# A change to a kernel

A Trainium2 kernel in raw Bass. Each change is traced through the code before it is run; then its result is given, and at the end why.

## The inputs

From the reference program:

~~~python
kernel_name = 'mk_macaron_d1_jaxref_r8_fa618f'
_drawn_inputs = setup_inputs
def setup_inputs(seed: int=0):
    np.random.seed(seed)
    _w = jnp.asarray
    def _L0_attn_setup():
        import jax, jax.numpy as jnp
        import numpy as np
        EMBED_DIM = 128
        NUM_HEADS = 16
        HEAD_DIM = EMBED_DIM // NUM_HEADS
        KERNEL_SIZE = 64
        B, L = (2, 256)
        key = jax.random.key(seed)
        ks = jax.random.split(key, 6)
        x = jax.random.normal(ks[0], (B, L, EMBED_DIM), dtype=jnp.float32)
        qkv_w = jax.random.normal(ks[1], (EMBED_DIM, 3 * EMBED_DIM), dtype=jnp.float32) / np.sqrt(EMBED_DIM)
        qkv_b = jnp.zeros((3 * EMBED_DIM,), dtype=jnp.float32)
        out_w = jax.random.normal(ks[2], (EMBED_DIM, EMBED_DIM), dtype=jnp.float32) / np.sqrt(EMBED_DIM)
        out_b = jnp.zeros((EMBED_DIM,), dtype=jnp.float32)
        proj = jax.random.normal(ks[3], (NUM_HEADS, HEAD_DIM, KERNEL_SIZE), dtype=jnp.float32) / np.sqrt(HEAD_DIM)
        return {'x': x, 'qkv_w': qkv_w, 'qkv_b': qkv_b, 'out_w': out_w, 'out_b': out_b, 'proj': proj}
    _L0_attn_in = _L0_attn_setup()
    def _L0_ffn_setup():
        import jax, jax.numpy as jnp
        import numpy as np
        B, S, D, F, E = (8, 128, 128, 512, 8)
        EPS = 1e-05
        key = jax.random.key(seed)
        ks = jax.random.split(key, 4)
        s = 0.02
        return {'input_features': jax.random.normal(ks[0], (B, S, D), jnp.float32), 'centroids': jax.random.normal(ks[1], (E, D), jnp.float32) * 0.1, 'ln_g': jnp.ones((E, D), jnp.float32), 'ln_b': jnp.zeros((E, D), jnp.float32), 'w1': jax.random.normal(ks[2], (E, D, F), jnp.float32) * s, 'b1': jnp.zeros((E, F), jnp.float32), 'w2': jax.random.normal(ks[3], (E, F, D), jnp.float32) * s, 'b2': jnp.zeros((E, D), jnp.float32)}
    _L0_ffn_in = _L0_ffn_setup()
    _d = {'L0_attn_x': _L0_attn_in['x'], 'L0_attn_qkv_w': _L0_attn_in['qkv_w'], 'L0_attn_qkv_b': _L0_attn_in['qkv_b'], 'L0_attn_out_w': _L0_attn_in['out_w'], 'L0_attn_out_b': _L0_attn_in['out_b'], 'L0_attn_proj': _L0_attn_in['proj'], 'L0_ffn_centroids': _L0_ffn_in['centroids'], 'L0_ffn_ln_g': _L0_ffn_in['ln_g'], 'L0_ffn_ln_b': _L0_ffn_in['ln_b'], 'L0_ffn_w1': _L0_ffn_in['w1'], 'L0_ffn_b1': _L0_ffn_in['b1'], 'L0_ffn_w2': _L0_ffn_in['w2'], 'L0_ffn_b2': _L0_ffn_in['b2']}
    _x0 = _d['L0_attn_x']
    _d['L0_attn_x'] = jax.random.normal(jax.random.fold_in(jax.random.key(seed), 1), (2, 1024, 128), dtype=_x0.dtype)
    del _x0
    return _d
def setup_inputs(seed=0):
    import zlib
    import numpy as np
    out = dict(_drawn_inputs(seed))
    spreads = {'L0_attn_qkv_b': (0.0, 0.1),
     'L0_attn_out_b': (0.0, 0.1),
     'L0_ffn_ln_g': (1.0, 0.6),
     'L0_ffn_ln_b': (0.0, 2.0),
     'L0_ffn_b1': (0.0, 0.558),
     'L0_ffn_b2': (0.0, 0.1)}
    factors = {}
    for name, (base, spread) in spreads.items():
        noise = np.random.default_rng([zlib.crc32(name.encode()), seed]).standard_normal(out[name].shape)
        drawn = base * np.exp(spread * noise) if base else spread * noise
        out[name] = jnp.asarray(drawn.astype(out[name].dtype))
    for name, factor in factors.items():
        out[name] = (out[name] * factor).astype(out[name].dtype)
    return out
~~~

## The kernel

This version passes the check below. Parts that the changes do not touch are left out, as marked.

~~~python
from contextlib import ExitStack
import concourse.bass as bass
from concourse import mybir
# ... lines 4 to 9 stand in the diff
LN_EPS = 1e-5
DEN_EPS = 1e-6
class FfnSignals:
    def __init__(self, sem, n):
        self.stats1 = sem(f"stats1_{n}")
        self.aggr1 = sem(f"aggr1_{n}")
# ... lines 16 to 26 stand in the diff
        self.gate = sem(f"gate_{n}")
        self.route = sem(f"route_{n}")
# ... lines 29 to 38 stand in the diff
        self.relu_act = sem(f"relu_act_{n}")
        self.relu_dve = sem(f"relu_dve_{n}")
        self.down = sem(f"down_{n}")
        self.rows_out = sem(f"rows_out_{n}")
        self.mixed = sem(f"mixed_{n}")
# ... lines 44 to 49 stand in the diff
    E, _, F = w1.shape
# ... lines 51 to 71 stand in the diff
            return ctx.enter_context(nc.sbuf_tensor(name, shape, dt))
        def sem(name):
            return ctx.enter_context(nc.semaphore(name))
        psum = ctx.enter_context(nc.psum_tensor("psum", [P, 8, 512], F32))
        ident = sb("ident", [P, P])
# ... lines 77 to 88 stand in the diff
        qkv_sb = sb("qkv_sb", [P, 3 * D])
        v_bias = sb("v_bias", [P, D])
        outw_sb = sb("outw_sb", [P, D])
        out_bias = sb("out_bias", [P, D])
        proj_sb = sb("proj_sb", [P, M])
        proj_wide = sb("proj_wide", [P, H, M])
        w_turned = sb("w_turned", [P, 2, P])
        w_feat = sb("w_feat", [P, 2, H * M])
        b_feat = sb("b_feat", [P, PAIRS, 2])
        x = sb("x", [P, NT + NB, D])
        f = sb("f", [P, NT, D])
        xn = sb("xn", [P, NT, D])
# ... lines 101 to 111 stand in the diff
        alpha = sb("alpha", [P, NT])
        is_best = sb("is_best", [P, NT, E])
        ranked = sb("ranked", [P, NT, E])
        best_rank = sb("best_rank", [P, NT])
        onehot = sb("onehot", [P, E, NT])
        n_e = sb("n_e", [P, E])
        over = sb("over", [P, E, NT])
# ... lines 119 to 124 left out
        offset = sb("offset", [P, E, NT])
        rank_at = sb("rank_at", [P, E, NT])
# ... lines 127 to 132 stand in the diff
        owner = sb("owner", [P, NS + 1], I32)
        rows_in = sb("rows_in", [P, 4, D])
        rec = sb("rec", [P, 4, REC])
        lnT = sb("lnT", [P, 2, P])
        hid = sb("hid", [P, 2, FC, P])
        rows_out = sb("rows_out", [P, 4, D])
        xa = sb("xa", [P, NB, D])
        xaT = sb("xaT", [P, NB, P])
        qT = sb("qT", [P, PAIRS, NB * P])
        kT = sb("kT", [P, PAIRS, NB * P])
        f_turned = qT[:, :, :].rearrange("p r t -> p (r t)")[:, 0:NT * P].rearrange("p (t q) -> p t q", q=P)
        v_raw = sb("v_raw", [P, NB, D])
        v_pair = sb("v_pair", [P, GROUPS, NB, PAIRS, 32])
# ... lines 146 to 151 stand in the diff
        heads_out = sb("heads_out", [P, PAIRS, 2, HD])
        heads_T = sb("heads_T", [P, P])
        proj_out = sb("proj_out", [P, D])
        stateT = sb("stateT", [P, 2, P])
        state = sb("state", [P, PAIRS, 32])
        x_loaded = [sem(f"x_loaded{q}") for q in range(NT // NB)]
# ... lines 158 to 165 stand in the diff
        cols_ready = sem("cols_ready")
        records_ready = sem("records_ready")
        wide_ready = sem("wide_ready")
        w_turned_psum = sem("w_turned_psum")
        w_turned_sb = sem("w_turned_sb")
# ... lines 171 to 177 stand in the diff
        wide_done = sem("wide_done")
# ... lines 179 to 198 left out
        def ring(o):
            return (1 + o) % 4
        def ring_value(i, o):
            return i * 4 + (12 + 16 * ((o + 1) // 4))
        def early(i, o, n):
            return isinstance(i, int) and i + o < n
        LOOP_FROM, LOOP_TO = 5, NS - 2
# ... lines 206 to 213 left out
        def _(sp):
            for q in range(NT // NB):
# ... lines 216 to 250 stand in the diff
                        sp.dma_start(out.rearrange("b (t p) d -> p (b t) d", p=P)[:, q * NB:(q + 1) * NB, :],
                                     x[:, q * NB:(q + 1) * NB, :]).then_inc(out_stored, 16)
# ... lines 253 to 259 stand in the diff
            nc.gpsimd.memset(eps_col[:, :], LN_EPS).then_inc(filled, 1)
            pool.wait_ge(filled, 6)
            nc.gpsimd.affine_select(out=ident[:, :], in_=ident[:, :], compare_op=ALU.not_equal, fill=1.0, base=0,
                                    pattern=[[-1, P]], channel_multiplier=1).then_inc(consts, 1)
            nc.gpsimd.affine_select(out=before[:, :], in_=before[:, :], compare_op=ALU.is_gt, fill=0.0, base=0,
                                    pattern=[[1, P]], channel_multiplier=-1).then_inc(consts, 1)
            nc.gpsimd.affine_select(out=causal[:, :], in_=causal[:, :], compare_op=ALU.is_ge, fill=0.0, base=0,
                                    pattern=[[1, P]], channel_multiplier=-1).then_inc(consts, 1)
            nc.gpsimd.iota(first_rank[:, :], pattern=[[-1, E]], base=E, channel_multiplier=0,
                           allow_small_or_imprecise_dtypes=True).then_inc(consts, 1)
            nc.gpsimd.iota(tile_edges[:, :], pattern=[[P, NT]], base=0, channel_multiplier=0,
# ... lines 271 to 279 stand in the diff
            nc.gpsimd.memset(v_pair[:, :, :, :, :], 0.0).then_inc(filled, 1)
# ... lines 281 to 287 left out
            nc.gpsimd.tensor_copy(records[:, :, B1:B1 + FC],
                                  cols[:, R_B1:R_B1 + E * FC].rearrange("p (e c) -> p e c", c=FC)
                                  ).then_inc(records_ready, 1)
# ... lines 291 to 294 left out
            for n in range(2):
                s = ffn[n]
                if n == 1:
                    with pool.Fori(0, B) as b:
                        for g in range(GROUPS):
# ... lines 300 to 302 left out
                            for k in range(NB):
                                nc.gpsimd.tensor_tensor(
                                    v_pair[:, g, k, :, 0:18].rearrange("p r (a d) -> p r a d", a=2)[:, :, :, 0:HD],
                                    src[:, k], bias, ALU.add).then_inc(v_ready, 1)
                                flat = v_head[:, g, k, :, :, :].rearrange("p r a w -> p r (a w)")
# ... lines 308 to 346 stand in the diff
                          ).then_inc(small_loaded, 16)
# ... lines 348 to 352 left out
            act.dma_start(records[:, :, W1:W1 + F], w1.rearrange("e d f -> d e f")).then_inc(experts_loaded, 16)
            act.dma_start(qkv_sb[:, :], qkv_w).then_inc(attn_loaded, 16)
            act.dma_start(proj_sb[:, :], proj.rearrange("h d m -> (h d) m")).then_inc(attn_loaded, 16)
            for c in range(FC):
                act.dma_start(records[:, :, W2 + c * D:W2 + (c + 1) * D],
                              w2[:, c * P:(c + 1) * P, :].rearrange("e p d -> p e d")).then_inc(experts_loaded, 16)
            act.dma_start(records[:, :, B2:B2 + D],
                          b2.rearrange("(o e) d -> o e d", o=1).broadcast_to([P, E, D])).then_inc(experts_loaded, 16)
            act.dma_start(v_bias[:, :], qkv_b.rearrange("(a d) -> a d", d=D)[2:3, :].broadcast_to([P, D])
                          ).then_inc(attn_loaded, 16)
            act.dma_start(outw_sb[:, :], out_w).then_inc(attn_loaded, 16)
            act.dma_start(out_bias[:, :], out_b.rearrange("(a d) -> a d", a=1).broadcast_to([P, D])
                          ).then_inc(attn_loaded, 16)
            def deviation(out_ap, var_ap, signal):
                nc.scalar.activation(out_ap, var_ap, ACT.Sqrt, bias=eps_col[:, 0:1]).then_inc(signal, 1)
            def blocks(q):
                return slice(q * NB, (q + 1) * NB)
# ... lines 370 to 395 stand in the diff
                    act.wait_ge(s.up, 2 * (i + o) + 1)
                    for c in range(FC // 2):
                        nc.scalar.activation(hid[:, par, c, :], psum[:, 4 + 2 * par, c * P:(c + 1) * P], ACT.Relu,
                                             bias=rec[:, ring(o), B1 + c:B1 + c + 1]).then_inc(s.relu_act, 1)
# ... lines 400 to 414 stand in the diff
                with act.Fori(LOOP_FROM, LOOP_TO - 3, 4) as i:
                    for o in range(4):
                        fetch(i, o + 2)
# ... lines 418 to 422 left out
                act.wait_ge(a_aggr, AGGR)
                deviation(dev[:, 0:NB], mv1[:, 1, 0:NB], a_dev)
                act.wait_ge(wide_done, 1)
                nc.scalar.activation(xaT[:, :, :], psum[:, 0, :], ACT.Copy).then_inc(wide_read, 1)
# ... lines 427 to 467 left out
        def _(pe):
# ... lines 469 to 473 left out
            for n in range(2):
                s = ffn[n]
                for q in range(NT // NB + 1):
                    if q < NT // NB:
                        pe.wait_ge(s.norm1, NB * (q + 1))
                        if q >= 2:
                            pe.wait_ge(s.f_turned_sb, q - 1)
                        for t in range(NB):
                            last = turn(q % 2, t * P, f[:, q * NB + t, :])
                        last.then_inc(s.f_turned, 1)
                    if q > 0:
# ... lines 485 to 487 left out
                        for t in range((q - 1) * NB, q * NB):
                            last = nc.tensor.matmul(psum[:, 2, t * E:(t + 1) * E], f_turned[:, t, :],
# ... lines 490 to 495 stand in the diff
                    last.then_inc(w_turned_psum, 1)
                    pe.wait_ge(w_turned_sb, 1)
                    pe.wait_ge(wide_ready, 1)
                    wide_flat = proj_wide[:, :, :].rearrange("p h m -> p (h m)")
                    for j in range(4):
                        nc.tensor.matmul(psum[:, 4 + j, :], w_turned[:, j // 2, :],
                                         wide_flat[:, (j % 2) * 512:(j % 2 + 1) * 512], start=True, stop=True
                                         ).then_inc(w_feat_psum, 1)
                    for r in range(PAIRS):
# ... lines 505 to 517 stand in the diff
                def up(i, o, par):
                    pe.wait_ge(s.inputs, i + (o + 1))
                    for c in range(FC):
                        last = nc.tensor.matmul(psum[:, 4 + 2 * par + c // 2, (c % 2) * P:(c % 2 + 1) * P],
                                                rec[:, ring(o), W1 + c * P:W1 + (c + 1) * P], lnT[:, par, :],
                                                start=True, stop=True)
                        if c % 2:
                            last.then_inc(s.up, 1)
                def down(i, o, par):
                    pe.wait_ge(s.relu_act, 2 * (i + o) + 2)
                    pe.wait_ge(s.relu_dve, 2 * (i + o) + 2)
                    for c in range(FC):
                        last = nc.tensor.matmul(psum[:, 2 + par, 0:D], hid[:, par, c, :],
                                                rec[:, ring(o), W2 + c * D:W2 + (c + 1) * D],
                                                start=(c == 0), stop=(c == FC - 1))
                    last.then_inc(s.down, 1)
                def tile_step(i, o):
                    up(i, o, (1 + o) % 2)
                    if not (isinstance(i, int) and i + o == NS - 1):
# ... lines 537 to 543 stand in the diff
                for o in range(-1, 4):
                    tile_step(1, o)
                with pe.Fori(LOOP_FROM, LOOP_TO - 3, 4) as i:
# ... lines 547 to 554 left out
                for t in range(NB):
                    last = turn(0, t * P, xa[:, t, :])
                last.then_inc(wide_done, 1)
                def values(b, g):
                    pe.wait_ge(wide_read, wide(b, g, 0))
                    for k in range(NB):
                        last = nc.tensor.matmul(psum[:, 1, k * P:(k + 1) * P], xaT[:, k, :], qkv_sb[:, 2 * D:3 * D],
# ... lines 562 to 570 left out
                def score(g, k, half):
                    at = slice(k * P, (k + 1) * P)
# ... lines 573 to 677 left out
        def _(dve):
            def norm_stats(tiles, source, stats_to, mv, stats_signal, aggr_signal, blocks_before):
                for k, t in enumerate(tiles):
                    nc.vector.bn_stats(stats_to[:, t, :], source(k)).then_inc(stats_signal, 1)
                q = slice(tiles[0], tiles[0] + NB)
                steps = blocks_before * AGGR
                dve.wait_ge(stats_signal, (blocks_before + 1) * NB)
                nc.vector.tensor_tensor(halves[:, 0, :], stats_to[:, q, 1], stats_to[:, q, 4], ALU.add
                                        ).then_inc(aggr_signal, 1)
                nc.vector.tensor_tensor(halves[:, 1, :], stats_to[:, q, 1], stats_to[:, q, 4], ALU.subtract
                                        ).then_inc(aggr_signal, 1)
                nc.vector.tensor_tensor(halves[:, 2, :], stats_to[:, q, 2], stats_to[:, q, 5], ALU.add
                                        ).then_inc(aggr_signal, 1)
                dve.wait_ge(aggr_signal, steps + 3)
                nc.vector.scalar_tensor_tensor(out=halves[:, 3, :], in0=halves[:, 1, :], scalar=0.25,
                                               in1=halves[:, 1, :], op0=ALU.mult, op1=ALU.mult
                                               ).then_inc(aggr_signal, 1)
                nc.vector.tensor_scalar(mv[:, 0, q], halves[:, 0, :], 0.5, None, ALU.mult).then_inc(aggr_signal, 1)
                dve.wait_ge(aggr_signal, steps + 5)
                nc.vector.scalar_tensor_tensor(out=mv[:, 1, q], in0=halves[:, 2, :], scalar=1.0 / D,
                                               in1=halves[:, 3, :], op0=ALU.mult, op1=ALU.add
                                               ).then_inc(aggr_signal, 1)
            def norm_apply(tiles, source, dest, mv, dev_, rstd_, dev_signal, rstd_signal, norm_signal, blocks_before):
                dve.wait_ge(dev_signal, blocks_before + 1)
                nc.vector.reciprocal(rstd_[:, tiles[0]:tiles[0] + NB], dev_[:, tiles[0]:tiles[0] + NB]
                                     ).then_inc(rstd_signal, 1)
                dve.wait_ge(rstd_signal, blocks_before + 1)
                for k, t in enumerate(tiles):
                    nc.vector.tensor_scalar(dest(k), source(k), mv[:, 0, t:t + 1], rstd_[:, t:t + 1],
                                            ALU.subtract, ALU.mult).then_inc(norm_signal, 1)
            for n in range(2):
# ... lines 709 to 748 stand in the diff
                link(nc.vector.tensor_tensor(ranked[:, :, :], is_best[:, :, :], over_first(first_rank[:, :], NT), ALU.mult))
# ... lines 750 to 759 stand in the diff
                tot3 = tot.rearrange("p (e t) -> p e t", t=NT)
                pre3 = psum[:, 3, 0:E * NT].rearrange("p (e t) -> p e t", t=NT)
                link(nc.vector.reduce_sum(n_e[:, :], tot3, AX_X))
                link(nc.vector.tensor_tensor(over[:, :, :], over_t(n_e[:, :], NT), over_first(tile_edges[:, :], E), ALU.is_gt))
# ... lines 764 to 767 left out
                link(nc.vector.tensor_tensor(start_e[:, :], tiles_upto[:, :], tiles_e[:, :], ALU.subtract))
                link(nc.vector.scalar_tensor_tensor(out=shift_e[:, :], in0=start_e[:, :], scalar=float(P),
                                                    in1=run_excl[:, :, 0], op0=ALU.mult, op1=ALU.subtract))
                link(nc.vector.tensor_tensor(offset[:, :, :], run_excl[:, :, :], over_t(shift_e[:, :], NT), ALU.add))
# ... lines 772 to 785 stand in the diff
                    dve.wait_ge(s.up, 2 * (i + o) + 2)
                    for c in range(FC // 2, FC):
                        nc.vector.tensor_scalar(hid[:, par, c, :], psum[:, 5 + 2 * par, (c - 2) * P:(c - 1) * P],
                                                rec[:, ring(o), B1 + c:B1 + c + 1], 0.0, ALU.add, ALU.max
                                                ).then_inc(s.relu_dve, 1)
                def result(i, o, par):
                    dve.wait_ge(s.down, i + (o + 1))
                    if not early(i, o, 4):
                        dve.wait_ge(s.rows_stored[ring(o)], ring_value(i, o - 4))
                    nc.vector.tensor_tensor(rows_out[:, ring(o), :], psum[:, 2 + par, 0:D],
                                            rec[:, ring(o), B2:B2 + D], ALU.add).then_inc(s.rows_out, 1)
# ... lines 797 to 808 left out
                for o in range(2):
                    tile_step(LOOP_TO, o)
# ... lines 811 to 817 stand in the diff
                    nc.vector.scalar_tensor_tensor(out=x[:, t, :], in0=mix[:, t, :], scalar=0.5,
                                                   in1=x[:, t, :], op0=ALU.mult, op1=ALU.add).then_inc(s.result, 1)
                if n == 1:
# ... lines 821 to 827 stand in the diff
                def mask(b, c, quad):
                    dve.wait_ge(scored, b * (4 * CHUNKS) + (4 * c + quad + 1))
                    nc.vector.tensor_tensor(scores[:, c % 2, quad, :, :],
                                            psum[:, 2 + quad, :].rearrange("p (r t) -> p r t", t=P),
                                            over_first(causal[:, :], NB), ALU.mult).then_inc(masked, 1)
                ctx4 = psum[:, 6, 0:2 * P].rearrange("p (r w) -> p r w", w=32)[:, :, 0:18].rearrange(
                    "p r (a w) -> p r a w", a=2)
                def divide(b, c):
                    dve.wait_ge(o_turned, b * CHUNKS + (c + 1))
                    nc.vector.tensor_scalar(den[:, :, :].unsqueeze(3), ctx4[:, :, :, HD:HD + 1], DEN_EPS, None,
                                            ALU.add).then_inc(den_ready, 1)
# ... lines 839 to 859 left out
                def add_out(b, c):
# ... lines 861 to 866 left out
                    at = bass.ds(b * CHUNKS + c, 1)
                    nc.vector.tensor_tensor(x[:, at, :], x[:, at, :], proj_out[:, :].unsqueeze(1), ALU.add
                                            ).then_inc(residual, 1)
                with dve.Fori(0, B) as b:
                    nc.vector.memset(state[:, :, :], 0.0).then_inc(state_ready, 1)
                    for g in range(GROUPS):
# ... lines 873 to 879 left out
                            mask(b, NB * g, quad)
# ... lines 881 to 891 stand in the diff
                                mask(b, c + 1, 1)
# ... lines 893 to 920 left out
~~~

## The check

Each version is built for the chip and then run in the instruction-level simulator with its race detector on. The run must end, and the outputs must be finite and agree with the reference within bounds. A version can fail by a data race, a semaphore race, a deadlock, NaN or inf, wrong values, a read of memory that it has not written, or a refusal by the build. The simulator fills memory that was never written with NaN and refuses most reads of bytes that still belong to an earlier tile.

## Change 1, to the kernel above

~~~diff
--- before.py
+++ after.py
@@ -4,6 +4,7 @@
 P = 128
 F32 = mybir.dt.float32
 I32 = mybir.dt.int32
+BF16 = mybir.dt.bfloat16
 ALU = mybir.AluOpType
 ACT = mybir.ActivationFunctionType
 AX_X = mybir.AxisListType.X
@@ -16,11 +17,11 @@
         self.dev1 = sem(f"dev1_{n}")
         self.rstd1 = sem(f"rstd1_{n}")
         self.norm1 = sem(f"norm1_{n}")
-        self.stats2 = sem(f"stats2_{n}")
-        self.aggr2 = sem(f"aggr2_{n}")
+        self.var2 = sem(f"var2_{n}")
         self.dev2 = sem(f"dev2_{n}")
         self.rstd2 = sem(f"rstd2_{n}")
         self.norm2 = sem(f"norm2_{n}")
+        self.xn_stored = sem(f"xn_stored_{n}")
         self.f_turned = sem(f"f_turned_{n}")
         self.f_turned_sb = sem(f"f_turned_sb_{n}")
         self.affinity = sem(f"affinity_{n}")
@@ -29,10 +30,11 @@
         self.onehot = sem(f"onehot_{n}")
         self.counts = sem(f"counts_{n}")
         self.table = sem(f"table_{n}")
-        self.positions = sem(f"positions_{n}")
-        self.scattered = sem(f"scattered_{n}")
+        self.place_hot = sem(f"place_hot_{n}")
+        self.inverse = sem(f"inverse_{n}")
+        self.sources = sem(f"sources_{n}")
+        self.targets = sem(f"targets_{n}")
         self.weights = sem(f"weights_{n}")
-        self.vectors = sem(f"vectors_{n}")
         self.rows_turned = sem(f"rows_turned_{n}")
         self.inputs = sem(f"inputs_{n}")
         self.up = sem(f"up_{n}")
@@ -44,6 +46,7 @@
         self.result = sem(f"result_{n}")
         self.rows_loaded = [sem(f"rows_loaded{r}_{n}") for r in range(4)]
         self.rows_stored = [sem(f"rows_stored{r}_{n}") for r in range(4)]
+        self.mix_loaded = [sem(f"mix_loaded{q}_{n}") for q in range(4)]
 def macaron_block(nc, x_in, qkv_w, qkv_b, out_w, out_b, proj, centroids, ln_g, ln_b, w1, b1, w2, b2, out):
     B, L, D = x_in.shape
     H, HD, M = proj.shape
@@ -51,21 +54,19 @@
     NT = B * L // P
     FC = F // P
     NS = (B * L + E * (P - 1)) // P
-    SPARE = 2
     NB = 4
     PAIRS = H // 2
     CHUNKS = L // P
     GROUPS = CHUNKS // NB
     assert D == P and F == 4 * P and H * HD == P and 2 * M == P and B * L % P == 0 and GROUPS == 2 and PAIRS == 8
     assert NS % 4 == 3
-    ZERO_DMAS = (NS + SPARE) // 5
-    assert ZERO_DMAS * 5 == NS + SPARE
+    assert NT // NB == 4
     AGGR = 6
     W1, W2, B2, B1, GG, BB = 0, F, F + FC * P, F + FC * P + D, F + FC * P + D + FC, F + FC * P + D + FC + 1
     REC = BB + 1
     R_B1, R_G, R_B, R_C, R_QB, NR = 0, E * FC, E * FC + E, E * FC + 2 * E, E * FC + 3 * E, E * FC + 3 * E + 2
-    sorted_in = nc.dram_tensor("sorted_in", [(NS + SPARE) * P, D], F32, kind="Internal").ap()
-    sorted_out = nc.dram_tensor("sorted_out", [NS * P, D], F32, kind="Internal").ap()
+    xn_rows = nc.dram_tensor("xn_rows", [NT * P, D], F32, kind="Internal").ap()
+    ffn_rows = nc.dram_tensor("ffn_rows", [(NT + 1) * P, D], F32, kind="Internal").ap()
     ctx = ExitStack()
     with ctx:
         def sb(name, shape, dt=F32):
@@ -77,12 +78,14 @@
         before = sb("before", [P, P])
         causal = sb("causal", [P, P])
         ones = sb("ones", [P, P])
-        zero_rows = sb("zero_rows", [P, 5 * D])
         head_block = sb("head_block", [P, H])
         first_rank = sb("first_rank", [P, E])
         tile_edges = sb("tile_edges", [P, NT])
         slots = sb("slots", [P, NS + 1])
         eps_col = sb("eps_col", [P, 1])
+        places = sb("places", [P, P])
+        partition = sb("partition", [P, 1])
+        spare_row = sb("spare_row", [P, 2])
         rows = sb("rows", [NR, P])
         cols = sb("cols", [P, NR])
         records = sb("records", [P, E, REC])
@@ -101,11 +104,10 @@
         mix = xn
         stats = sb("stats", [P, NT, 6])
         mv1 = sb("mv1", [P, 2, NT])
-        mv2 = sb("mv2", [P, 2, NT])
         halves = sb("halves", [P, 4, NB])
         dev = sb("dev", [P, NT])
         rstd = sb("rstd", [P, NT])
-        stats_b = sb("stats_b", [P, NT, 6])
+        var_b = sb("var_b", [P, 2, NT])
         dev_b = sb("dev_b", [P, NT])
         rstd_b = sb("rstd_b", [P, NT])
         best = sb("best", [P, NT])
@@ -127,6 +129,13 @@
         chosen_at = sb("chosen_at", [P, E, NT])
         pos_f = sb("pos_f", [P, NT])
         pos = sb("pos", [P, NT], I32)
+        tile_place = sb("tile_place", [P, 2, NT], I32)
+        tile_place_f = sb("tile_place_f", [P, 2, NT])
+        token_f = sb("token_f", [P, NS + 1])
+        source = sb("source", [P, NS + 1], I32)
+        empty_row = sb("empty_row", [P, NS + 1])
+        target_f = sb("target_f", [P, NS + 1])
+        target = sb("target", [P, NS + 1], I32)
         passed = sb("passed", [P, NS + 1, E])
         owner_f = sb("owner_f", [P, NS + 1])
         owner_at = sb("owner_at", [P, NS + 1])
@@ -146,6 +155,9 @@
         v_head = sb("v_head", [P, GROUPS, NB, PAIRS, 2, 32])
         k_rows = sb("k_rows", [P, PAIRS, P])
         scores = sb("scores", [P, 2, 4, NB, P])
+        hot = scores[:, :, :, :, :].rearrange("p a b c d -> p (a b c d)").bitcast(BF16)
+        place_hot = hot[:, 0:NT * P].rearrange("p (t k) -> p t k", k=P)
+        tile_hot = hot[:, NT * P:NT * (P + 3 * (NS + 1))].rearrange("p (t a s) -> p t a s", a=3, s=NS + 1)
         o_sb = sb("o_sb", [P, 2, P])
         den = sb("den", [P, PAIRS, 2])
         inv_den = sb("inv_den", [P, PAIRS, 2])
@@ -158,8 +170,6 @@
         small_loaded = sem("small_loaded")
         attn_loaded = sem("attn_loaded")
         experts_loaded = sem("experts_loaded")
-        zeros_ready = sem("zeros_ready")
-        zeroed = sem("zeroed")
         filled = sem("filled")
         consts = sem("consts")
         cols_psum = sem("cols_psum")
@@ -171,7 +181,6 @@
         w_feat_psum = sem("w_feat_psum")
         w_feat_sb = sem("w_feat_sb")
         b_feat_psum = sem("b_feat_psum")
-        gathered = [sem(f"gathered{t}") for t in range(NT)]
         out_stored = sem("out_stored")
         ffn = [FfnSignals(sem, n) for n in range(2)]
         a_stats, a_aggr, a_dev, a_rstd, a_norm = (sem(f"a_{s}") for s in ("stats", "aggr", "dev", "rstd", "norm"))
@@ -216,35 +225,18 @@
                 sp.dma_start(x[:, q * NB:(q + 1) * NB, :],
                              x_in.rearrange("b (t p) d -> p (b t) d", p=P)[:, q * NB:(q + 1) * NB, :]
                              ).then_inc(x_loaded[q], 16)
-            sp.wait_ge(zeros_ready, 1)
-            for q in range(ZERO_DMAS):
-                sp.dma_start(sorted_in.rearrange("(t p) d -> p t d", p=P)[:, 5 * q:5 * q + 5, :],
-                             zero_rows[:, :].rearrange("p (t d) -> p t d", d=D)).then_inc(zeroed, 16)
             for n in range(2):
                 s = ffn[n]
-                def load(i, o):
-                    if not early(i, o, 4):
-                        sp.wait_ge(s.rows_turned, i + (o - 3))
-                    sp.dma_start(rows_in[:, ring(o), :], sorted_in[bass.ds((i + o) * P, P), :]
-                                 ).then_inc(s.rows_loaded[ring(o)], 16)
-                def store(i, o):
-                    sp.wait_ge(s.rows_out, i + (o + 1))
-                    sp.dma_start(sorted_out[bass.ds((i + o) * P, P), :], rows_out[:, ring(o), :]
-                                 ).then_inc(s.rows_stored[ring(o)], 16)
-                sp.wait_ge(s.scattered, 16 * NT)
-                for o in range(-1, 3):
-                    load(1, o)
-                for o in range(-1, 4):
-                    load(1, o + 4)
-                    store(1, o)
-                with sp.Fori(LOOP_FROM, LOOP_TO - 3, 4) as i:
-                    for o in range(4):
-                        load(i, o + 4)
-                        store(i, o)
-                for o in range(2):
-                    store(LOOP_TO, o)
-                for o in (2, 3):
-                    sp.wait_ge(s.rows_loaded[ring(o)], ring_value(LOOP_TO, o))
+                for q in range(NT // NB):
+                    sp.wait_ge(s.norm2, NB * (q + 1))
+                    sp.dma_start(xn_rows.rearrange("(t p) d -> p t d", p=P)[:, q * NB:(q + 1) * NB, :],
+                                 xn[:, q * NB:(q + 1) * NB, :]).then_inc(s.xn_stored, 16)
+                for o in range(-2, 2):
+                    sp.wait_ge(s.rows_stored[ring(o)], ring_value(LOOP_TO, o))
+                for q in range(NT // NB):
+                    sp.dma_start(mix[:, q * NB:(q + 1) * NB, :],
+                                 ffn_rows.rearrange("(t p) d -> p t d", p=P)[:, q * NB:(q + 1) * NB, :]
+                                 ).then_inc(s.mix_loaded[q], 16)
                 if n == 1:
                     for q in range(NT // NB):
                         sp.wait_ge(s.result, NB * (q + 1))
@@ -253,7 +245,6 @@
                     sp.wait_ge(out_stored, 16 * (NT // NB))
         @block.gpsimd
         def _(pool):
-            nc.gpsimd.memset(zero_rows[:, :], 0.0).then_inc(zeros_ready, 1)
             fills = [(ident, 0.0), (before, 1.0), (causal, 1.0), (ones, 1.0), (head_block, 1.0)]
             for n, (t, value) in enumerate(fills):
                 nc.gpsimd.memset(t[:, :], value).then_inc(filled, 1)
@@ -271,9 +262,17 @@
                            allow_small_or_imprecise_dtypes=True).then_inc(consts, 1)
             nc.gpsimd.iota(slots[:, :], pattern=[[1, NS + 1]], base=0, channel_multiplier=0,
                            allow_small_or_imprecise_dtypes=True).then_inc(consts, 1)
+            nc.gpsimd.iota(places[:, :], pattern=[[1, P]], base=0, channel_multiplier=0,
+                           allow_small_or_imprecise_dtypes=True).then_inc(consts, 1)
+            nc.gpsimd.iota(partition[:, :], pattern=[[0, 1]], base=0, channel_multiplier=1,
+                           allow_small_or_imprecise_dtypes=True).then_inc(consts, 1)
+            nc.gpsimd.iota(spare_row[:, 0:1], pattern=[[0, 1]], base=NT * P, channel_multiplier=1,
+                           allow_small_or_imprecise_dtypes=True).then_inc(consts, 1)
+            nc.gpsimd.iota(spare_row[:, 1:2], pattern=[[0, 1]], base=-NT * P, channel_multiplier=-1,
+                           allow_small_or_imprecise_dtypes=True).then_inc(consts, 1)
             nc.gpsimd.affine_select(out=head_block[:, :], in_=head_block[:, :], compare_op=ALU.is_ge, fill=0.0,
                                     base=0, pattern=[[-HD, H]], channel_multiplier=1).then_inc(consts, 1)
-            pool.wait_ge(consts, 7)
+            pool.wait_ge(consts, 11)
             nc.gpsimd.affine_select(out=head_block[:, :], in_=head_block[:, :], compare_op=ALU.is_ge, fill=0.0,
                                     base=HD - 1, pattern=[[HD, H]], channel_multiplier=-1).then_inc(consts, 1)
             nc.gpsimd.memset(x[:, NT:NT + NB, :], 0.0).then_inc(filled, 1)
@@ -308,39 +307,25 @@
                                 for a in range(2):
                                     nc.gpsimd.tensor_tensor(flat[:, :, 41 * a:41 * a + HD], src[:, k, :, a, :],
                                                             bias[:, :, a, :], ALU.add).then_inc(v_ready, 1)
-                if n == 0:
-                    pool.wait_ge(zeroed, 16 * ZERO_DMAS)
-                pool.wait_ge(s.positions, 1)
-                pool.wait_ge(s.norm2, NT)
-                for t in range(NT):
-                    pool.indirect_dma_start(
-                        out=sorted_in[:, :], out_offset=bass.IndirectOffsetOnAxis(ap=pos[:, t:t + 1], axis=0),
-                        in_=xn[:, t, :], in_offset=None).then_inc(s.scattered, 16)
-                if n == 0:
-                    pool.wait_ge(experts_loaded, 16 * (2 + FC))
-                    pool.wait_ge(records_ready, 3)
-                pool.wait_ge(s.table, 1)
-                def fetch(i, o):
-                    at = pool.value_load(owner[0:1, bass.ds(i + o, 1)], min_val=0, max_val=(E - 1) * REC)
-                    if not early(i, o, 4):
-                        pool.wait_ge(s.rows_out, i + (o - 3))
-                    pool.wait_ge(s.weights, i + (o + 1))
-                    flat = records[:, :, :].rearrange("p e r -> p (e r)")[:, B2:]
-                    nc.gpsimd.tensor_copy(rec[:, ring(o), B2:REC], flat[:, bass.ds(at, REC - B2)]
-                                          ).then_inc(s.vectors, 1)
-                for o in range(-1, 4):
-                    fetch(1, o)
-                with pool.Fori(LOOP_FROM, LOOP_TO - 3, 4) as i:
-                    for o in range(4):
-                        fetch(i, o)
-                for o in range(2):
-                    fetch(LOOP_TO, o)
-                for o in range(-2, 2):
-                    pool.wait_ge(s.rows_stored[ring(o)], ring_value(LOOP_TO, o))
-                for t in range(NT):
-                    pool.indirect_dma_start(
-                        out=mix[:, t, :], out_offset=None, in_=sorted_out[:, :],
-                        in_offset=bass.IndirectOffsetOnAxis(ap=pos[:, t:t + 1], axis=0)).then_inc(gathered[t], 16)
+                pool.wait_ge(s.xn_stored, 16 * (NT // NB))
+                pool.wait_ge(s.sources, 1)
+                AHEAD = 3
+                for j in range(-AHEAD, NS):
+                    m = j + AHEAD
+                    if m < NS:
+                        if m >= 4:
+                            pool.wait_ge(s.rows_turned, m - 3)
+                        pool.indirect_dma_start(
+                            out=rows_in[:, m % 4, :], out_offset=None, in_=xn_rows[:, :],
+                            in_offset=bass.IndirectOffsetOnAxis(ap=source[:, m:m + 1], axis=0)
+                            ).then_inc(s.rows_loaded[m % 4], 16)
+                    if j == 0:
+                        pool.wait_ge(s.targets, 1)
+                    if j >= 0:
+                        pool.wait_ge(s.rows_out, j + 1)
+                        pool.indirect_dma_start(
+                            out=ffn_rows[:, :], out_offset=bass.IndirectOffsetOnAxis(ap=target[:, j:j + 1], axis=0),
+                            in_=rows_out[:, j % 4, :], in_offset=None).then_inc(s.rows_stored[j % 4], 16)
         @block.scalar
         def _(act):
             act.dma_start(rows[R_B1:R_B1 + E * FC, :], b1.rearrange("e (c p) -> (e c) p", p=P)
@@ -370,26 +355,21 @@
             act.wait_ge(filled, 6)
             for n in range(2):
                 s = ffn[n]
-                for step in range(NT // NB + 2):
+                for step in range(NT // NB + 1):
                     if step < NT // NB:
                         act.wait_ge(s.aggr1, AGGR * (step + 1))
                         deviation(dev[:, blocks(step)], mv1[:, 1, blocks(step)], s.dev1)
                     q = step - 1
-                    if 0 <= q < NT // NB:
+                    if q >= 0:
                         act.wait_ge(s.f_turned, q + 1)
                         nc.scalar.activation(f_turned[:, blocks(q), :], psum[:, q % 2, :], ACT.Copy
                                              ).then_inc(s.f_turned_sb, 1)
-                        act.wait_ge(s.aggr2, AGGR * (q + 1))
-                        deviation(dev_b[:, blocks(q)], mv2[:, 1, blocks(q)], s.dev2)
-                if n == 0:
-                    act.wait_ge(w_turned_psum, 1)
-                    nc.scalar.activation(w_turned[:, :, :], psum[:, 4, 0:2 * P], ACT.Copy).then_inc(w_turned_sb, 1)
-                    for j in range(4):
-                        act.wait_ge(w_feat_psum, j + 1)
-                        nc.scalar.activation(w_feat[:, j // 2, (j % 2) * 512:(j % 2 + 1) * 512],
-                                             psum[:, 4 + j, :], ACT.Copy).then_inc(w_feat_sb, 1)
-                    act.wait_ge(b_feat_psum, 1)
-                    nc.scalar.activation(b_feat[:, :, :], psum[:, 1, 0:2 * PAIRS], ACT.Copy).then_inc(w_feat_sb, 1)
+                act.wait_ge(s.var2, 2)
+                deviation(dev_b[:, :], var_b[:, 1, :], s.dev2)
+                act.wait_ge(s.rstd2, 1)
+                for t in range(NT):
+                    nc.scalar.activation(xn[:, t, :], f[:, t, :], ACT.Copy, scale=rstd_b[:, t:t + 1]
+                                         ).then_inc(s.norm2, 1)
                 act.wait_ge(s.route, 1)
                 nc.scalar.activation(alpha[:, :], best[:, :], ACT.Sigmoid).then_inc(s.gate, 1)
                 def relu(i, o, par):
@@ -400,15 +380,25 @@
                 def fetch(i, o):
                     at = act.value_load(owner[0:1, bass.ds(i + o, 1)], min_val=0, max_val=(E - 1) * REC)
                     if not early(i, o, 4):
-                        act.wait_ge(s.down, i + (o - 3))
+                        act.wait_ge(s.rows_out, i + (o - 3))
                     flat = records[:, :, :].rearrange("p e r -> p (e r)")
-                    nc.scalar.activation(rec[:, ring(o), W1:B2], flat[:, bass.ds(at, B2 - W1)], ACT.Copy
+                    nc.scalar.activation(rec[:, ring(o), :], flat[:, bass.ds(at, REC)], ACT.Copy
                                          ).then_inc(s.weights, 1)
                 if n == 0:
                     act.wait_ge(experts_loaded, 16 * (2 + FC))
+                    act.wait_ge(records_ready, 3)
                 act.wait_ge(s.table, 1)
                 for o in range(-1, 1):
                     fetch(1, o)
+                if n == 0:
+                    act.wait_ge(w_turned_psum, 1)
+                    nc.scalar.activation(w_turned[:, :, :], psum[:, 4, 0:2 * P], ACT.Copy).then_inc(w_turned_sb, 1)
+                    for j in range(4):
+                        act.wait_ge(w_feat_psum, j + 1)
+                        nc.scalar.activation(w_feat[:, j // 2, (j % 2) * 512:(j % 2 + 1) * 512],
+                                             psum[:, 4 + j, :], ACT.Copy).then_inc(w_feat_sb, 1)
+                    act.wait_ge(b_feat_psum, 1)
+                    nc.scalar.activation(b_feat[:, :, :], psum[:, 1, 0:2 * PAIRS], ACT.Copy).then_inc(w_feat_sb, 1)
                 for o in range(-1, 4):
                     fetch(1, o + 2)
                     relu(1, o, (1 + o) % 2)
@@ -490,6 +480,20 @@
                                                     cols[:, R_C:R_C + E], start=True, stop=True)
                 last.then_inc(s.affinity, 1)
                 if n == 0:
+                    pe.wait_ge(consts, 12)
+                pe.wait_ge(s.onehot, 1)
+                hot = onehot[:, :, :].rearrange("p e t -> p (e t)")
+                nc.tensor.matmul(psum[:, 3, 0:E * NT], before[:, :], hot, start=True, stop=True)
+                nc.tensor.matmul(psum[:, 3, E * NT:2 * E * NT], ones[:, :], hot, start=True, stop=True
+                                 ).then_inc(s.counts, 1)
+                for q in range(NT // NB):
+                    pe.wait_ge(s.place_hot, q + 1)
+                    for t in range(q * NB, (q + 1) * NB):
+                        last = nc.tensor.matmul(psum[:, 2, 0:3 * (NS + 1)], place_hot[:, t, :],
+                                                tile_hot[:, t, :, :].rearrange("p a s -> p (a s)"),
+                                                start=(t == 0), stop=(t == NT - 1))
+                last.then_inc(s.inverse, 1)
+                if n == 0:
                     pe.wait_ge(attn_loaded, 80)
                     for a in range(2):
                         last = turn(4, a * P, qkv_sb[:, a * D:(a + 1) * D])
@@ -505,13 +509,6 @@
                         last = nc.tensor.matmul(psum[:, 1, 2 * r:2 * r + 2], wide_flat[:, r * P:(r + 1) * P],
                                                 cols[:, R_QB:R_QB + 2], start=True, stop=True)
                     last.then_inc(b_feat_psum, 1)
-                if n == 0:
-                    pe.wait_ge(consts, 8)
-                pe.wait_ge(s.onehot, 1)
-                hot = onehot[:, :, :].rearrange("p e t -> p (e t)")
-                nc.tensor.matmul(psum[:, 3, 0:E * NT], before[:, :], hot, start=True, stop=True)
-                nc.tensor.matmul(psum[:, 3, E * NT:2 * E * NT], ones[:, :], hot, start=True, stop=True
-                                 ).then_inc(s.counts, 1)
                 def turn_rows(i, o, par):
                     pe.wait_ge(s.rows_loaded[ring(o)], ring_value(i, o))
                     turn(par, 0, rows_in[:, ring(o), :]).then_inc(s.rows_turned, 1)
@@ -537,7 +534,7 @@
                         turn_rows(i, o + 1, o % 2)
                     if not early(i, o, 1):
                         down(i, o - 1, o % 2)
-                pe.wait_ge(s.positions, 1)
+                pe.wait_ge(s.targets, 1)
                 if n == 0:
                     pe.wait_ge(w_feat_sb, 5)
                 turn_rows(1, -1, 0)
@@ -709,40 +706,38 @@
                 s = ffn[n]
                 if n == 1:
                     dve.wait_ge(residual, NT)
-                for step in range(NT // NB + 2):
+                for step in range(NT // NB + 1):
                     if step < NT // NB:
                         q = step
-                        ts_ = list(range(q * NB, (q + 1) * NB))
                         if n == 0:
                             dve.wait_ge(x_loaded[q], 16)
-                        norm_stats(ts_, lambda k: x[:, q * NB + k, :], stats, mv1, s.stats1, s.aggr1, q)
+                        norm_stats(list(range(q * NB, (q + 1) * NB)), lambda k: x[:, q * NB + k, :], stats, mv1,
+                                   s.stats1, s.aggr1, q)
                     if n == 0 and step == 0:
                         dve.wait_ge(cols_psum, 1)
                         nc.vector.tensor_copy(cols[:, :], psum[:, 3, 0:NR]).then_inc(cols_ready, 1)
                     q = step - 1
-                    if 0 <= q < NT // NB:
-                        ts_ = list(range(q * NB, (q + 1) * NB))
-                        norm_apply(ts_, lambda k: x[:, q * NB + k, :], lambda k: f[:, q * NB + k, :], mv1, dev, rstd,
-                                   s.dev1, s.rstd1, s.norm1, q)
-                        dve.wait_ge(s.norm1, NB * (q + 1))
-                        norm_stats(ts_, lambda k: f[:, q * NB + k, :], stats_b, mv2, s.stats2, s.aggr2, q)
-                    q = step - 2
-                    if 0 <= q < NT // NB:
-                        ts_ = list(range(q * NB, (q + 1) * NB))
-                        norm_apply(ts_, lambda k: f[:, q * NB + k, :], lambda k: xn[:, q * NB + k, :], mv2, dev_b,
-                                   rstd_b, s.dev2, s.rstd2, s.norm2, q)
+                    if q >= 0:
+                        norm_apply(list(range(q * NB, (q + 1) * NB)), lambda k: x[:, q * NB + k, :],
+                                   lambda k: f[:, q * NB + k, :], mv1, dev, rstd, s.dev1, s.rstd1, s.norm1, q)
+                dve.wait_ge(s.rstd1, NT // NB)
+                nc.vector.tensor_tensor(var_b[:, 0, :], mv1[:, 1, :], rstd[:, :], ALU.mult).then_inc(s.var2, 1)
+                dve.wait_ge(s.var2, 1)
+                nc.vector.tensor_tensor(var_b[:, 1, :], var_b[:, 0, :], rstd[:, :], ALU.mult).then_inc(s.var2, 1)
                 route = [0]
-                def link(ins):
-                    route[0] += 1
+                def link(ins, count=1):
+                    route[0] += count
                     ins.then_inc(s.route, 1)
                     dve.wait_ge(s.route, route[0])
                 def over_t(ap, width):
                     return ap.unsqueeze(2).broadcast_to([P, ap.shape[1], width])
                 def over_first(ap, count):
                     return ap.unsqueeze(1).broadcast_to([P, count, ap.shape[1]])
+                dve.wait_ge(s.dev2, 1)
+                nc.vector.reciprocal(rstd_b[:, :], dev_b[:, :]).then_inc(s.rstd2, 1)
                 dve.wait_ge(s.affinity, 1)
                 if n == 0:
-                    dve.wait_ge(consts, 8)
+                    dve.wait_ge(consts, 12)
                 aff = psum[:, 2, 0:NT * E].rearrange("p (t e) -> p t e", e=E)
                 link(nc.vector.reduce_max(best[:, :], aff, AX_X))
                 link(nc.vector.tensor_tensor(is_best[:, :, :], aff, over_t(best[:, :], E), ALU.is_ge))
@@ -750,10 +745,6 @@
                 link(nc.vector.reduce_max(best_rank[:, :], ranked[:, :, :], AX_X))
                 nc.vector.tensor_tensor(onehot[:, :, :].rearrange("p e t -> p t e"), ranked[:, :, :],
                                         over_t(best_rank[:, :], E), ALU.is_equal).then_inc(s.onehot, 1)
-                if n == 0:
-                    dve.wait_ge(attn_loaded, 80)
-                    nc.vector.tensor_tensor(proj_wide[:, :, :], over_first(proj_sb[:, :], H),
-                                            over_t(head_block[:, :], M), ALU.mult).then_inc(wide_ready, 1)
                 dve.wait_ge(s.counts, 1)
                 dve.wait_ge(s.onehot, 1)
                 tot = psum[:, 3, E * NT:2 * E * NT]
@@ -772,14 +763,41 @@
                 link(nc.vector.tensor_tensor(rank_at[:, :, :], pre3, offset[:, :, :], ALU.add))
                 link(nc.vector.tensor_tensor(chosen_at[:, :, :], rank_at[:, :, :], onehot[:, :, :], ALU.mult))
                 link(nc.vector.reduce_sum(pos_f[:, :], chosen_at[:, :, :].rearrange("p e t -> p t e"), AX_X))
-                nc.vector.tensor_copy(pos[:, :], pos_f[:, :]).then_inc(s.positions, 1)
+                link(nc.vector.tensor_copy(pos[:, :], pos_f[:, :]))
+                nc.vector.tensor_scalar(tile_place[:, 0, :], pos[:, :], P.bit_length() - 1, None,
+                                        ALU.logical_shift_right).then_inc(s.route, 1)
+                link(nc.vector.tensor_scalar(tile_place[:, 1, :], pos[:, :], P - 1, None, ALU.bitwise_and), 2)
+                link(nc.vector.tensor_copy(tile_place_f[:, :, :], tile_place[:, :, :]))
+                link(nc.vector.tensor_tensor(tile_hot[:, :, 0, :], over_t(tile_place_f[:, 0, :], NS + 1),
+                                             over_first(slots[:, :], NT), ALU.is_equal))
+                nc.vector.tensor_scalar(tile_hot[:, :, 1, :], tile_hot[:, :, 0, :], partition[:, 0:1], None,
+                                        ALU.mult)
+                nc.vector.tensor_tensor(tile_hot[:, :, 2, :], tile_hot[:, :, 0, :],
+                                        over_t(places[:, 0:NT], NS + 1), ALU.mult)
+                for q in range(NT // NB):
+                    nc.vector.tensor_tensor(place_hot[:, q * NB:(q + 1) * NB, :], over_first(places[:, :], NB),
+                                            over_t(tile_place_f[:, 1, q * NB:(q + 1) * NB], P), ALU.is_equal
+                                            ).then_inc(s.place_hot, 1)
                 link(nc.vector.tensor_tensor(passed[:, :, :], over_t(slots[:, :], E), over_first(tiles_upto[:, :], NS + 1), ALU.is_ge))
                 link(nc.vector.reduce_sum(owner_f[:, :], passed[:, :, :], AX_X))
                 link(nc.vector.tensor_scalar(owner_at[:, :], owner_f[:, :], float(E - 1), float(REC), ALU.min, ALU.mult))
                 nc.vector.tensor_copy(owner[:, :], owner_at[:, :]).then_inc(s.table, 1)
+                if n == 0:
+                    dve.wait_ge(attn_loaded, 80)
+                    nc.vector.tensor_tensor(proj_wide[:, :, :], over_first(proj_sb[:, :], H),
+                                            over_t(head_block[:, :], M), ALU.mult).then_inc(wide_ready, 1)
+                dve.wait_ge(s.inverse, 1)
+                inv = psum[:, 2, 0:3 * (NS + 1)].rearrange("p (a s) -> p a s", a=3)
+                link(nc.vector.tensor_scalar(empty_row[:, :], inv[:, 0, :], spare_row[:, 1:2], spare_row[:, 0:1],
+                                             ALU.mult, ALU.add))
+                link(nc.vector.tensor_scalar(token_f[:, :], inv[:, 2, :], float(P), None, ALU.mult))
+                link(nc.vector.tensor_tensor(token_f[:, :], inv[:, 1, :], token_f[:, :], ALU.add))
+                nc.vector.tensor_copy(source[:, :], token_f[:, :]).then_inc(s.sources, 1)
+                link(nc.vector.tensor_tensor(target_f[:, :], token_f[:, :], empty_row[:, :], ALU.add))
+                nc.vector.tensor_copy(target[:, :], target_f[:, :]).then_inc(s.targets, 1)
                 def scaled(i, o, par):
                     dve.wait_ge(s.rows_turned, i + (o + 1))
-                    dve.wait_ge(s.vectors, i + (o + 1))
+                    dve.wait_ge(s.weights, i + (o + 1))
                     nc.vector.tensor_scalar(lnT[:, par, :], psum[:, par, 0:P], rec[:, ring(o), GG:GG + 1],
                                             rec[:, ring(o), BB:BB + 1], ALU.mult, ALU.add).then_inc(s.inputs, 1)
                 def relu(i, o, par):
@@ -811,7 +829,8 @@
                 result(LOOP_TO, 1, 0)
                 dve.wait_ge(s.gate, 1)
                 for t in range(NT):
-                    dve.wait_ge(gathered[t], 16 * (n + 1))
+                    if t % NB == 0:
+                        dve.wait_ge(s.mix_loaded[t // NB], 16)
                     nc.vector.scalar_tensor_tensor(out=mix[:, t, :], in0=mix[:, t, :], scalar=alpha[:, t:t + 1],
                                                    in1=f[:, t, :], op0=ALU.mult, op1=ALU.add).then_inc(s.mixed, 1)
                     dve.wait_ge(s.mixed, t + 1)
@@ -821,7 +840,7 @@
                     continue
                 dve.wait_ge(s.result, NT)
                 dve.wait_ge(filled, 9)
-                dve.wait_ge(consts, 8)
+                dve.wait_ge(consts, 12)
                 norm_stats(list(range(NB)), lambda k: x[:, k, :], stats, mv1, a_stats, a_aggr, 0)
                 norm_apply(list(range(NB)), lambda k: x[:, k, :], lambda k: xa[:, k, :], mv1, dev, rstd,
                            a_dev, a_rstd, a_norm, 0)
@@ -881,11 +900,11 @@
                         blocks = b * GROUPS + (g + 1)
                         for k in range(NB):
                             c = NB * g + k
-                            source = lambda j: x[:, bass.ds(blocks * NB + j, 1), :].squeeze(1)
+                            next_x = lambda j: x[:, bass.ds(blocks * NB + j, 1), :].squeeze(1)
                             if k == 0:
-                                norm_stats(list(range(NB)), source, stats, mv1, a_stats, a_aggr, blocks)
+                                norm_stats(list(range(NB)), next_x, stats, mv1, a_stats, a_aggr, blocks)
                             if k == 1:
-                                norm_apply(list(range(NB)), source, lambda j: xa[:, j, :], mv1, dev, rstd,
+                                norm_apply(list(range(NB)), next_x, lambda j: xa[:, j, :], mv1, dev, rstd,
                                            a_dev, a_rstd, a_norm, blocks)
                             if k < NB - 1:
                                 mask(b, c + 1, 0)
~~~

### Trace

1. Hunks in order.
- BF16 is added. Semaphores `stats2`, `aggr2`, `positions`, `scattered`, `vectors`, `zeros_ready`, `zeroed` and `gathered` go. `var2`, `xn_stored`, `place_hot`, `inverse`, `sources`, `targets` and `mix_loaded[4]` come.
- DRAM `sorted_in`/`sorted_out` become `xn_rows` [2048,128] and `ffn_rows` [2176,128].
- SBUF: `zero_rows`, `mv2` and `stats_b` go. `places`, `partition`, `spare_row`, `var_b`, `tile_place`, `tile_place_f`, `token_f`, `source`, `empty_row`, `target_f`, `target` come. `place_hot`/`tile_hot` alias `scores` as bf16.
- SP: stores xn and loads `mix`. Pool: four iotas, gathers into `rows_in`, scatters from `rows_out`.
- ACT: one second deviation, xn scaling, full-record fetch, w_feat copies moved later.
- PE: counts and inverse matmuls (banks 3, 2) before the w_turned work.
- DVE: second variance by product, one-hot tables, `source`/`target`, waits changed; a lambda is renamed `next_x`.

2. Sizes. NT=16, NS=(2048+1016)//128=23, NS+1=24. `scores` holds 2*4*4*128=4096 fp32, so 8192 bf16. `place_hot` ends at 2048 and `tile_hot` at 16*(128+72)=3200. It fits. SBUF loses 3072 bytes (2560+128+384) and gains under 2 KiB. The semaphore count falls by 8.

3. `consts`: three affine_selects, first_rank, tile_edges, slots, four new iotas and the first head_block make 11, then 12. The waits say 11 and 12. `filled` never counted the zero_rows memset, so 6 and 9 stand.

4. Does the algebra of the second norm hold? `f` has mean near 0 and variance var1*rstd1². `var_b[:,1]` is exactly this, with `var2` waited at 1 between the two products. ACT waits `var2` 2, DVE waits `dev2` 1, and ACT waits `rstd2` 1 before `scale=rstd_b[:, t:t+1]`. A [128,1] scale pointer is a legal ACTIVATE operand. ACT already waited `f_turned` 4, so every f block is written.

5. Inverse table. For position pos, pos>>7 is the slot and pos&127 the place; int32 in and out, raw-bit ops. `link(..., 2)` counts the unlinked shift plus itself, so the wait covers both. `tile_hot[...,0,:]` is linked before planes 1 and 2 read it. Plane values reach at most 127 and 15, exact in bf16. The matmul sums one nonzero term per filled (place, slot), giving 1, p and t in fp32.

6. Planes 1 and 2 carry no increment. Can PE read them early? PE waits `s.place_hot, q + 1`, incremented by a DVE op issued after both. VectorE's queue is strict FIFO, and the Trainium skill's VectorE page says that the next op does not start until the pipe empties. The increment comes from an engine instruction on its completion, so earlier writes are done. The remaining reliance is on the detector crediting this order.

7. Bank 2 holds `aff` in columns 0:128 and inverse in 0:72. The aff reads are linked before `onehot`, hence before `place_hot`. One group is open: start at t=0, stop at t=15. DVE reads `inv` after `inverse`. `down` writes banks 2 and 3 only after `pe.wait_ge(s.targets, 1)`, which follows the linked inv reads and the bank 3 reads.

8. Values. Filled: empty_row = -(2048+p)+(2048+p) = 0, target = 128t+p'. Empty: token 0, source row 0 (written), target 2048+p, at most 2175 of 2176. `token_f` is linked before its in-place add and before both readers. Rows 0..2047 are each written once, and `mix` loads only those. No NaN is picked up.

9. Can scatters collide in the spare rows? Within one DMA, 2048+p is unique per partition. Across DMAs, partly filled or empty tiles write the same 2048+p rows. `result` waits the store four back, so up to four stores may be in flight, and the skill says two DMAs through one engine are not ordered. Nobody reads those rows, so values cannot suffer, but a detector resolving each address could report write against write. The old kernel already issued 16 unordered scatters, each naming the whole `sorted_in[:, :]`. A detector going by the named range across DMAs would have flagged those. This point stays open, as those older rows were disjoint.

10. Pool ring. Gathers m=0..3 need no turn; m=4 (j=1) waits `rows_turned` 1; m=22 (j=19) waits 19. That frees slot m%4. `rows_loaded` never has two in flight per slot. PE waits 16, 32, and so on by `ring_value`. Scatter j waits `rows_out` j+1. SP's final waits are 80, 96, 96, 96 for slots 19..22: ring 3 used five times, the others six. The counts match.

11. Deadlock? Turn of row j+1 needs the gather issued at pool iteration j-2, after `rows_out` j-2, meaning row j-3, which PE finished in step j-2. This closes. ACT at row r fetches slot r+2; slot 4 waits `rows_out` 1, whose down(0) runs in PE step 1 with relu(0) already issued. DVE's step order is left out; nothing printed makes a cycle.

12. Setup order at n=0: DVE signals `table`, then `wide_ready`, then waits `inverse`. PE finishes inverse before waiting `w_turned_sb`. ACT waits `table`, fetches two, then serves w_turned. `w_feat_sb` 5 gates banks 1 and 4 to 7. No cycle.

13. `rec` is now written by ACT alone. ACT's relu bias read follows `s.up`, whose chain passes `inputs` and DVE's wait on `weights`, so its own write is complete. Reuse waits `rows_out` of row j-4, the last B2 reader, itself after down, relu and scaled.

14. The xn/mix alias: the mix load follows rows_stored, which pool issued after `xn_stored` 64. At n=1, xn_rows stores follow all n=0 gathers by the same chain. DVE overwrites `scores` at n=1 after `residual` NT, past the last PE use by the printed order. Each `mix_loaded[q]` is per n, with one DMA at 16. `source` as a tensor no longer clashes, as the lambda is `next_x` and the function parameters shadow it.

15. Forecast: the counts, banks and values close. The riskiest new access is the scatter into spare rows 2048+p: the reader side closes by `ffn_rows...[:, q * NB:(q + 1) * NB, :]`, which stops at row 2047, while write against write stays possible as a report. Next is the uncounted `tile_hot` write, closed by the later `place_hot` increment. A pass is the more likely result, with a data race the main alternative.

Verdict before the run: it passes the check (chance of passing: 70 in 100).

### Result

The version failed with a data race.

~~~text
RaceCondition: Single-core race (core 0)
WRITE(ffn_rows) without proper synchronization with prior op WRITE(ffn_rows) that updates rows_stored2_0 to 80, but this WRITE only waited on rows_stored2_0 >= 64. Both are SDMA packets (numbered per (queue, engine) ring, over the whole run, in the order their producers registered them): prior is packet #40 on SWDGE queue 0 (qPoolDynamic) engine 8; current is packet #42 on SWDGE queue 0 (qPoolDynamic) engine 8: same ring (engine 8), but no packet from #40 up to (not including) #42 carries DMB or WB, and a bit on the later packet itself orders nothing before it. Remedy: DMB or WB on the earlier [cut]
Prior Instruction I-299 :  PL DMACopy out=[dt.float32@ffn_rows_set:[[128, 2176], [1, 128]]] in=[dt.float32@rows_out_set+256:[[512, 128], [1, 128]], dt.int32@target_set+18:[[24, 128], [1, 1]], R[Pool_last_index_297]] queue=qPoolDynamic mode=Copy oob_is_err=True cce_op=AluOpType.bypass single_packet=False ant_dge_precooked=False  update:S[rows_stored2_0]+=16
Current Instruction I-307 :  PL DMACopy out=[dt.float32@ffn_rows_set:[[128, 2176], [1, 128]]] in=[dt.float32@rows_out_set+384:[[512, 128], [1, 128]], dt.int32@target_set+19:[[24, 128], [1, 1]], R[Pool_last_index_305]] queue=qPoolDynamic mode=Copy oob_is_err=True cce_op=AluOpType.bypass single_packet=False ant_dge_precooked=False  update:S[rows_stored3_0]+=16
~~~

## Trying a fix

Step 9 left this open. I-299 is scatter 18 (`target_set+18`, `rows_stored2_0` to 80), I-307 scatter 19, assured only of 64; both likely name the same row 2048+p. The cut message suggests a barrier. Giving each slot its own spare rows removes the overlap and keeps stores overlapping.

~~~diff
--- before.py
+++ after.py
@@ -67,5 +67,5 @@
     R_B1, R_G, R_B, R_C, R_QB, NR = 0, E * FC, E * FC + E, E * FC + 2 * E, E * FC + 3 * E, E * FC + 3 * E + 2
     xn_rows = nc.dram_tensor("xn_rows", [NT * P, D], F32, kind="Internal").ap()
-    ffn_rows = nc.dram_tensor("ffn_rows", [(NT + 1) * P, D], F32, kind="Internal").ap()
+    ffn_rows = nc.dram_tensor("ffn_rows", [(NT + NS) * P, D], F32, kind="Internal").ap()
     ctx = ExitStack()
     with ctx:
@@ -86,5 +86,5 @@
         places = sb("places", [P, P])
         partition = sb("partition", [P, 1])
-        spare_row = sb("spare_row", [P, 2])
+        spare_row = sb("spare_row", [P, 2, NS + 1])
         rows = sb("rows", [NR, P])
         cols = sb("cols", [P, NR])
@@ -267,7 +267,7 @@
             nc.gpsimd.iota(partition[:, :], pattern=[[0, 1]], base=0, channel_multiplier=1,
                            allow_small_or_imprecise_dtypes=True).then_inc(consts, 1)
-            nc.gpsimd.iota(spare_row[:, 0:1], pattern=[[0, 1]], base=NT * P, channel_multiplier=1,
+            nc.gpsimd.iota(spare_row[:, 0, :], pattern=[[P, NS + 1]], base=NT * P, channel_multiplier=1,
                            allow_small_or_imprecise_dtypes=True).then_inc(consts, 1)
-            nc.gpsimd.iota(spare_row[:, 1:2], pattern=[[0, 1]], base=-NT * P, channel_multiplier=-1,
+            nc.gpsimd.iota(spare_row[:, 1, :], pattern=[[-P, NS + 1]], base=-NT * P, channel_multiplier=-1,
                            allow_small_or_imprecise_dtypes=True).then_inc(consts, 1)
             nc.gpsimd.affine_select(out=head_block[:, :], in_=head_block[:, :], compare_op=ALU.is_ge, fill=0.0,
@@ -789,6 +789,6 @@
                 dve.wait_ge(s.inverse, 1)
                 inv = psum[:, 2, 0:3 * (NS + 1)].rearrange("p (a s) -> p a s", a=3)
-                link(nc.vector.tensor_scalar(empty_row[:, :], inv[:, 0, :], spare_row[:, 1:2], spare_row[:, 0:1],
-                                             ALU.mult, ALU.add))
+                link(nc.vector.tensor_tensor(empty_row[:, :], inv[:, 0, :], spare_row[:, 1, :], ALU.mult))
+                link(nc.vector.tensor_tensor(empty_row[:, :], empty_row[:, :], spare_row[:, 0, :], ALU.add))
                 link(nc.vector.tensor_scalar(token_f[:, :], inv[:, 2, :], float(P), None, ALU.mult))
                 link(nc.vector.tensor_tensor(token_f[:, :], inv[:, 1, :], token_f[:, :], ALU.add))
~~~

An empty place p of slot s now targets 2048+128s+p, so no two scatters of one pass share a row. Slot 22 reaches 4991 of 4992 rows; column 23 is never scattered. Filled places still cancel exactly, the `consts` count stays 12, and `link` counts the extra operation. `spare_row` grows to 192 bytes per partition. The remaining risk is a fault in the mix loads or the second pass, which the first run never reached. Chance of passing: 84 in 100.

The patched version passed the check.

The run confirms that slot-private spare rows satisfy the race detector over both passes; the patched version was not run on a chip. It cures the fault: the shared target is gone, no wait between the stores was added, and stores still overlap. It gives up one more vector operation per pass with the `route` wait of its `link`, a larger `spare_row` and 22 more tiles of `ffn_rows`. No second place with this slip shows in the printed code.

## Why change 1 failed

The rule that decides the case is that, with neither a completion wait nor a barrier between them, a write after an earlier write is not ordered within one ring, nor across engines. Before the change disjoint rows protected the stores: each wrote its own `sorted_out[bass.ds((i + o) * P, P), :]`.

On a chip only unread rows are contested: the `mix` loads stop at row 2047. Only the checker objects; not run on a chip.

The trace in hindsight. The forecast was wrong. Step 9 reached the exact fault but left it open, and step 15 ranked it below a pass. It saw that a detector resolving each address could report the pair, but did not settle whether this one does.

Its own comparison pointed the other way. The old kernel passed with 16 unordered scatters naming all of `sorted_in[:, :]`, which suggests that the checker resolves actual rows. Those rows were disjoint; here the 23 tiles have 2944 places for 2048 tokens, so 896 empty places share 128 rows. Write against write needs no reader to be a race.

Step 6 leaned on the pipe drain, which the skill's VectorE page says is not a data-visibility fence. The two `tile_hot` writes without increments remain in the patched version, and the simulator accepted them there; that settles nothing about the chip. The waits and counts in steps 2, 3 and 10 recount correctly.

To carry over. When an indirect scatter sends unused entries to dump rows, list the targets across all scatters in flight, not just within one. If two can name the same row with neither a completion wait nor a barrier between them, forecast a write-write race even though nobody reads the row.
